# A change to a kernel

A Trainium2 kernel in raw Bass. Each change is traced through the code before it is run; then its result is given, and at the end why.

## The inputs

From the reference program:

~~~python
kernel_name = 'mk_early_fusion_embed_d1_tok_img768_r4_804004'
~~~

The reference program's inputs, by name, type and shape:

~~~text
x: float32 [64, 3, 64, 64]
x_txt: int32 [64, 77]
mask_BS_i1_0: int32 [64, 77]
pos_BS: int32 [64, 77]
mask_BS_i0_1: int32 [64, 77]
itok_BS_0_3: int32 [64, 77]
itok_BS_0_9: int32 [64, 77]
L0_tok_W: float32 [192, 768]
L0_tok_b: float32 [192]
L0_txt_W_word: float32 [30522, 192]
L0_txt_W_type: float32 [2, 192]
L0_txt_W_pos: float32 [128, 192]
L0_txt_W_match_ent: float32 [2, 192]
L0_txt_W_sf_ent: float32 [4, 192]
L0_txt_W_match_tok: float32 [2, 192]
L0_txt_W_sf_tok: float32 [4, 192]
L0_txt_W_etype: float32 [10, 192]
L0_txt_W_atype_ent: float32 [2, 192]
L0_txt_W_amatch: float32 [4, 192]
L0_txt_ln_gamma: float32 [192]
L0_txt_ln_beta: float32 [192]
L0_attn_w_qkv: float32 [192, 768]
L0_attn_temp: float32 [12, 1]
L0_attn_w_out: float32 [768, 192]
L0_attn_b_out: float32 [192]
L0_ffn_P: float32 [8, 192, 16]
L0_ffn_C: float32 [8, 64, 16]
L0_ffn_W1: float32 [8, 64, 16, 32]
L0_ffn_b1: float32 [8, 64, 32]
L0_ffn_W2: float32 [8, 64, 32, 16]
L0_ffn_b2: float32 [8, 64, 16]
L0_ffn_G1: float32 [128, 64]
L0_ffn_g1b: float32 [64]
L0_ffn_G2: float32 [64, 192]
L0_ffn_g2b: float32 [192]
~~~

## The kernel

This version passes the check below. Parts that the changes do not touch are left out, as marked.

~~~python
from contextlib import ExitStack
import numpy as np
import concourse.bass as bass
from concourse import mybir
from concourse.alu_op_type import AluOpType as ALU
ACT = mybir.ActivationFunctionType
AX = mybir.AxisListType
F32 = mybir.dt.float32
BF16 = mybir.dt.bfloat16
I32 = mybir.dt.int32
B = 64
NI, NT = 16, 77
N = NI + NT
TOK = B * N
D = 192
D1 = D - 128
KIN = 768
KC = KIN // 128
JJ = 11
TT = 112
SMALL = 26
HEADS, DH = 12, 64
INNER = HEADS * DH
CH = INNER // 128
UB = 4
UT = UB * N
ST = 124
SUB = UT // ST
UNITS = B // UB
S, R, M, H, G = 8, 16, 64, 32, 64
E = S * M
TN = 496
TILES = TOK // TN
TSUB = TN // ST
EB, KH = M // 16, H // 8
PAIRS = S // 2
BLOCKS = 2 * EB
QUADS = BLOCKS * PAIRS
ZP = [0, 0, 0, 1, 1, 2]
WP = [0, 1, 2, 0, 1, 0]
ZROWS = 6 * R + 3
SENTINEL = -3.0e38
LATE = 28200
ARENA = 38840
CHOSEN = 3.0e38
EPS_TXT, EPS_LN = 1e-12, 1e-5
DUOS = 2 * QUADS
POOL_DUOS = [d for d in range(DUOS) if d % 3 == 0]
DVE_LIST = [d for d in range(DUOS) if d not in POOL_DUOS]
RING = 7
AHEAD = 4
BIAS_AFTER = 12
OUT1_AT, OUT2_AT = 8, (11, 13)
def ring_slots():
    slots = []
    for d in range(DUOS):
        slots += [(d, 0), (d, 1)]
        for q, name in ((OUT1_AT, "f1"), (OUT2_AT[0], "f2_0"), (OUT2_AT[1], "f2_1")):
            if d == 2 * q + AHEAD + 1:
                slots.append((name, 0))
    return slots + [None] * (-len(slots) % RING)
SLOTS = ring_slots()
SLOT_OF = {x: i for i, x in enumerate(SLOTS) if x}
WRAPS = [d for d in range(DUOS) if SLOT_OF[d, 0] % RING == RING - 1]
SPLIT = [d for d in DVE_LIST if d % 2 == 0 or d in WRAPS]
DVE_GATES = len(DVE_LIST) + len(SPLIT)
def wait(eng, sem, value):
    if isinstance(value, int) and value <= 0:
        return
    eng.wait_ge(sem, value)
def dve_gated(tile, duo, piece=1):
    before = sum(1 + (d in SPLIT) for d in DVE_LIST if d < duo)
    own = 0 if duo not in DVE_LIST else 1 + piece if duo in SPLIT else 1
    return DVE_GATES * tile + before + own
def pool_gated(tile, duo):
    return len(POOL_DUOS) * tile + sum(d <= duo for d in POOL_DUOS)
def bank_of(x):
    return SLOT_OF[x] % RING
def bank_user_before(tile, x):
    at = SLOT_OF[x] - RING
    while True:
        if at < 0:
            at, tile = at + len(SLOTS), tile - 1
        user = SLOTS[at]
        if user and not (isinstance(tile, int) and tile <= 0 and isinstance(user[0], str)):
            return tile, user
        at -= RING
def first_of_half_block(duo, mine):
    return not any(d in mine for d in range(duo - duo % 8 + duo % 2, duo, 2))
def build(nc, t):
    with ExitStack() as ctx:
        def sem(name):
            return ctx.enter_context(nc.semaphore(name))
        def sb(name, shape, dt=F32):
            return ctx.enter_context(nc.sbuf_tensor(name, shape, dt))
        h0 = nc.dram_tensor("h0_scratch", (TOK, D), F32, kind="Internal").ap()
        h1d = nc.dram_tensor("h1_scratch", (TOK, D), F32, kind="Internal").ap()
        zq = nc.dram_tensor("z_parts", (3, S * R, TOK), BF16, kind="Internal").ap()
        bq = nc.dram_tensor("bias_codes", (S * R, TOK), F32, kind="Internal").ap()
        gq = nc.dram_tensor("gates", (E, TOK), F32, kind="Internal").ap()
        ident = sb("ident", [128, 128])
        w1s = sb("w1_stack", [ZROWS, E * H], BF16)
# ... lines 103 to 107 left out
        arena = sb("arena", [128, ARENA])
        class Carver:
            def __init__(self, start=0, end=ARENA):
                self.at, self.end = start, end
# ... lines 112 to 124 left out
        ring = ctx.enter_context(nc.psum_tensor("ring", [128, RING, 512], F32))
        code_bank = ctx.enter_context(nc.psum_tensor("code", [128, 512], F32))
# ... lines 127 to 223 left out
        gg = c2(ST, [SUB, E])
        ct = Carver(LATE, LATE + 3 * 1024 + 3 * 256)
        gh = ct(128, [4, UT])
        bt = ct(128, [UT])
        c3 = Carver()
        gst = c3(128, [2, PAIRS, TN])
        zst = c3(ZROWS, [2, PAIRS, TN], BF16)
        assert c3.at <= attended_end
        hid = c3(128, [2, 2, TN])
        gated = c3(128, [2, PAIRS, KH, TN])
        comb = c3(128, [TN])
        code = c3(128, [TN])
        y1 = c3(G + 1, [TN])
        bias_t = c3(128, [TN])
        h1t = c3(ST, [TSUB, D])
        outt = c3(ST, [2, TSUB, D])
        s_w = sem("weights_loaded")
        s_w1f, s_w2f, s_b2f = sem("w1_raw_loaded"), sem("w2_raw_loaded"), sem("b2_raw_loaded")
        s_const = sem("pool_constants")
# ... lines 243 to 292 left out
        s_gat, s_pg = sem("hidden_gated"), sem("hidden_gated_by_pool")
        s_code, s_comb = sem("chunk_decoded"), sem("code_copied")
        s_f1, s_y1, s_f2, s_out = sem("g1_product"), sem("g1_gelu"), sem("g2_product"), sem("out_added")
        s_h1l, s_od = sem("h1_loaded"), [sem("out_stored0"), sem("out_stored1")]
        def wait_apart(eng, *waits):
            held = [(sm, v if isinstance(v, int) else eng.to_reg(v)) for sm, v in waits]
            if any(not isinstance(v, int) for _, v in held):
                eng.wait_ge(s_const, 1)
            for sm, v in held:
                wait(eng, sm, v)
        def duo_banks(duo):
            low = bank_of((duo, 0))
            assert duo not in WRAPS
            return ring[:, low:low + 2, 0:TN]
        def duo_bank(duo, k):
            return ring[:, bank_of((duo, k)), 0:TN]
        def gt_bank(s):
            return (banks[0], banks[1], pair1[:, 1])[s]
        def chunk(s, hb, k):
            return (s * KH + k) * EB + hb
        h0_b = h0.rearrange("(b n) d -> b n d", b=B)
# ... lines 314 to 320 left out
        def units_first(ap, e):
            return ap.rearrange("p (e k m h) -> p e k h m", e=EB, k=KH, m=16)[:, e]
        def stacked(ap, e):
            return ap.rearrange("p (k h e m) -> p e k h m", e=EB, k=KH, m=16)[:, e]
# ... lines 325 to 328 left out
        def stage1_over(eng):
            eng.wait_ge(s_todma[0], 64 * 6)
            eng.wait_ge(s_todma[1], 64 * 5)
            eng.wait_ge(s_idma[0], 16 * 4)
            eng.wait_ge(s_idma[1], 16 * 4)
            eng.wait_ge(s_ws, 2)
            eng.wait_ge(s_bc, 1)
            eng.wait_ge(s_w2c, 1)
        def has(u):
            return not isinstance(u, int) or 0 <= u < UNITS
        def stage2_over(eng):
            eng.wait_ge(s_stack, 16 * 9)
            wait(eng, s_h1d, 16 * UNITS)
            wait(eng, s_zd, 48 * UNITS)
            wait(eng, s_gd, 16 * UNITS)
            wait(eng, s_bd, 16 * UNITS)
        block = ctx.enter_context(nc.Block())
        @block.sync
        def _(sp):
            sp.dma_start(widx, t["word_ids"]).then_inc(s_ix, 16)
            sp.dma_start(rowidx, t["row_index"]).then_inc(s_tl, 16)
            sp.dma_start(small_ids, t["small_ids"]).then_inc(s_tl, 16)
            sp.dma_start(pos_ids, t["pos_ids"][0:1, :].to_broadcast([128, B * NT])).then_inc(s_tl, 16)
            sp.dma_start(wpos, t["w_pos"]).then_inc(s_tl, 16)
            sp.dma_start(wsmall, t["w_small"]).then_inc(s_tl, 16)
            sp.dma_start(tgam, t["gamma"][0:1, :].to_broadcast([TT, D])).then_inc(s_tl, 16)
            sp.dma_start(tbet, t["beta"][0:1, :].to_broadcast([TT, D])).then_inc(s_tl, 16)
            sp.dma_start(wtok, t["tok_w"].rearrange("(c p) e -> p c e", p=128)).then_inc(s_xt, 16)
            sp.dma_start(tokb, t["tok_b"]).then_inc(s_xt, 16)
# ... lines 358 to 377 left out
            def store_text(jj, par):
                wait_apart(sp, (s_to, jj + 1))
                for bb in range(4):
                    dst = h0_b[16 * bb:16 * bb + 16, bass.ds(NI + 7 * jj, 7), :]
                    sp.dma_start(dst, tout[:, par, bb]).then_inc(s_todma[par], 16)
# ... lines 383 to 396 left out
            def load_x0(u):
                wait_apart(sp, (s_xn["A"], u))
                sp.dma_start(x0, h0_u[u]).then_inc(s_x0, 16)
            def load_xr(u):
                wait_apart(sp, (s_xb, u))
                sp.dma_start(xr, h0_u[u]).then_inc(s_xr, 16)
            def store_h1(u):
                wait_apart(sp, (s_h1, u + 1))
                sp.dma_start(h1_u[u], h1).then_inc(s_h1d, 16)
            def store_codes(u):
                wait_apart(sp, (s_z3, u + 1))
                for p in range(3):
                    sp.dma_start(zq[p, :, bass.ds(u * UT, UT)], zh[:, p]).then_inc(s_zd, 16)
            def store_gates(u):
                wait_apart(sp, (s_gc, SUB * (u + 1)))
                sp.dma_start(gq_w[:, :, bass.ds(u * UT, UT)], gh).then_inc(s_gd, 16)
            def store_bias(u):
                wait_apart(sp, (s_bt, u + 1))
                sp.dma_start(bq[:, bass.ds(u * UT, UT)], bt).then_inc(s_bd, 16)
# ... lines 416 to 440 left out
            def load_codes(tile, half):
                for i in range(6):
                    sp.dma_start(zst[R * i:R * i + R, half],
                                 zq_r[ZP[i], half, :, :, bass.ds(tile * TN, TN)]).then_inc(s_zl[half], 16)
            def load_gates(tile, o):
                for h in range(2):
                    sp.dma_start(gst[64 * h:64 * h + 64, o],
                                 gq_r[o, :, :, bass.ds(tile * TN, TN)]).then_inc(s_gl[o], 16)
# ... lines 449 to 458 left out
            def load_bias(tile):
                wait_apart(sp, (s_cb, tile))
                sp.dma_start(bias_t, bq[:, bass.ds(tile * TN, TN)]).then_inc(s_bl, 16)
            def load_h1(tile):
                wait_apart(sp, (s_out, TSUB // 2 * tile))
                sp.dma_start(h1t, h1_t[tile]).then_inc(s_h1l, 16)
            def store_out(tile, par):
                wait_apart(sp, (s_out, TSUB // 2 * (tile + 1)))
                sp.dma_start(out_t[tile], outt[:, par]).then_inc(s_od[par], 16)
# ... lines 468 to 471 left out
            def refill(tile, o):
                wait_apart(sp, (s_hp1, DUOS * (tile - 1) + DUOS // 2 * (o + 1)))
                load_codes(tile, o)
                last = DUOS // 2 * (o + 1) - 1
                wait_apart(sp, (s_gat, dve_gated(tile - 1, last)), (s_pg, pool_gated(tile - 1, last)))
                load_gates(tile, o)
# ... lines 478 to 494 left out
        def _(pool):
            p_ = nc.gpsimd
            p_.iota(iota_i, pattern=[[0, 1]], base=0, channel_multiplier=1).then_inc(s_const, 1)
            p_.memset(ones_row, 1.0)
            p_.memset(mhalf, -0.5).then_inc(s_const, 1)
            def gather(jj, par):
                wait_apart(pool, (s_emb, jj - 1))
                p_.tensor_copy(wnow[:, par], widx[:, bass.ds(4 * jj, 4)]).then_inc(s_wnow, 1)
                wait_apart(pool, (s_wnow, jj + 1))
                for bb in range(4):
                    p_.indirect_dma_start(
                        word[:, par, bb], None, t["w_word"],
                        bass.IndirectOffsetOnAxis(ap=wnow[:, par, bb:bb + 1], axis=0)).then_inc(s_word[par], 16)
            def text_rstd(jj):
                wait_apart(pool, (s_tmv, jj + 1))
                p_.tensor_scalar_add(tve, tmv[:, :, 1], EPS_TXT).then_inc(s_tve, 1)
                pool.wait_ge(s_tve, jj + 1)
                p_.tensor_tensor(trs, tve, mhalf, ALU.pow).then_inc(s_trs, 1)
            pool.wait_ge(s_ix, 16)
            gather(0, 0)
# ... lines 515 to 541 left out
            p_.memset(lsel, 0.0)
            p_.memset(mh2, -0.5).then_inc(s_c2, 1)
            pool.wait_ge(s_c2, 7)
            def rstd(k, u, eps):
                wait_apart(pool, (s_mv[k], u + 1), (s_xn[k], u))
                p_.tensor_scalar_add(ve[k], mv[k][:, :, 1], eps).then_inc(s_ve[k], 1)
                pool.wait_ge(s_ve[k], u + 1)
                p_.tensor_tensor(rs[k], ve[k], mh2, ALU.pow).then_inc(s_rs[k], 1)
            def z_rest(u):
                pool.wait_ge(s_z1, u + 1)
                p_.tensor_tensor(zr, zf, zh[:, 0], ALU.subtract).then_inc(s_zr, 1)
            def z_part3(u):
                pool.wait_ge(s_z2, u + 1)
                p_.tensor_tensor(zh[:, 2], zr, zh[:, 1], ALU.subtract).then_inc(s_z3, 1)
            def shift(u, s):
                pool.wait_ge(s_v8, SUB * u + s + 1)
                wait(pool, s_se, SUB * u)
                p_.tensor_tensor(sd[:, s].rearrange("p (a b) -> p a b", a=S), sc[:, s, :, 0:M],
                                 v8[:, s, :, 0:1].to_broadcast([ST, S, M]), ALU.subtract).then_inc(s_sd, 1)
            def gates(u, s):
                pool.wait_ge(s_gr, SUB * u + s + 1)
                wait(pool, s_gt, SUB * u)
                p_.tensor_tensor(gg[:, s].rearrange("p (a b) -> p a b", a=S),
                                 gu[:, s].rearrange("p (a b) -> p a b", a=S),
                                 gr[:, s].unsqueeze(2).to_broadcast([ST, S, M]), ALU.mult).then_inc(s_gg, 1)
            def w2_pi(u, c):
                pool.wait_ge(s_wpi, CH * u + c + 1)
                p_.tensor_tensor(w2pi[:, c], wpi[:, c], wv[:, c], ALU.mult).then_inc(s_w2pi, 1)
            def attended(u, c):
                if c == 0:
                    pool.wait_ge(s_na, u + 1)
                    pool.wait_ge(s_w2pi, CH * (u + 1))
                o = wpi[:, c].rearrange("p (b n) -> p b n", b=UB)
                p_.tensor_tensor(o, o, natt[:, c].unsqueeze(2).to_broadcast([128, UB, N]), ALU.mult).then_inc(s_o, 1)
            def residual_biased(u):
                pool.wait_ge(s_xr, 16 * (u + 1))
                wait(pool, s_h1, u)
                p_.tensor_tensor(xb, xr, bout.unsqueeze(1).to_broadcast([ST, SUB, D]), ALU.add).then_inc(s_xb, 1)
            def pass_pool(i):
                a, b, g = i, i - 1, i - 2
# ... lines 582 to 613 left out
                pass_pool(i)
            with pool.Fori(4, UNITS - 1) as i:
                pass_pool(i)
            for i in range(UNITS - 1, UNITS + 2):
                pass_pool(i)
            stage2_over(pool)
            pool.wait_ge(s_ones, 1)
            p_.memset(y1[G:G + 1], 1.0).then_inc(s_ones, 1)
            def gate_duo(tile, duo):
                quad, a = divmod(duo, 2)
                block, j = divmod(quad, PAIRS)
                if duo == first_pool[block // EB]:
                    pool.wait_ge(s_gl[block // EB], 32 * (tile + 1))
                if first_of_half_block(duo, POOL_DUOS):
                    wait(pool, s_code, QUADS * tile + PAIRS * (block - 2) + 2 * a + 2)
                pool.wait_ge(s_hid, DUOS * tile + duo + 1)
                p_.tensor_tensor(gated[:, block % 2, j, 2 * a:2 * a + 2], hid[:, POOL_DUOS.index(duo) % 2],
                                 gst[:, block // EB, j].unsqueeze(1).to_broadcast([128, 2, TN]),
                                 ALU.mult).then_inc(s_pg, 1)
            def add_bias(tile):
                wait_apart(pool, (s_comb, tile + 1), (s_bl, 16 * (tile + 1)))
                p_.tensor_tensor(code, comb, bias_t, ALU.add).then_inc(s_cb, 1)
            first_pool = [min(d for d in POOL_DUOS if d >= DUOS // 2 * o) for o in range(2)]
            def pool_tile(tile, first):
                for duo in POOL_DUOS:
                    gate_duo(tile, duo)
                    if duo == BIAS_AFTER and not first:
                        add_bias(tile - 1)
# ... lines 642 to 646 left out
        def _(act):
            a_ = nc.scalar
            def image(k):
                act.wait_ge(s_ips, k + 1)
                wait(act, s_idma[k % 2], 16 * (k // 2))
                a_.copy(img[:, k % 2], banks[k % 2][:, 0:D]).then_inc(s_iev, 1)
                act.wait_ge(s_iev, k + 1)
                act.dma_start(h0_b[8 * k:8 * k + 8, 0:NI, :], img[:, k % 2]).then_inc(s_idma[k % 2], 16)
            def mean_off(jj):
                act.wait_ge(s_tneg, jj + 1)
                wait(act, s_tmul, jj - 1)
                for bb in range(4):
                    last = a_.activation(tnorm[:, jj % 2, bb], emb[:, jj % 2, D * bb:D * bb + D], ACT.Identity,
                                         bias=tneg[:, bb:bb + 1])
                last.then_inc(s_xm, 1)
            def b2_placed():
                for o in range(2):
                    rows = slice(64 * o, 64 * o + 64)
                    last = a_.copy(b2p[rows, :, 16 * o:16 * o + 16], b2f[rows])
                last.then_inc(s_bc, 1)
            for jj in range(JJ):
# ... lines 668 to 683 left out
                if jj == 8:
                    act.wait_ge(s_w2f, 16 * 2 * EB * EB)
                    w2v = w2f.rearrange("p g (j o) (k r) -> p g o j k r", o=2, r=R)
                    w2o = w2p[:].rearrange("p (j o k g) c -> p g o j k c", j=PAIRS, o=2, k=KH)
# ... lines 688 to 696 left out
            def xT(k, u):
                act.wait_ge(s_tp[k], u + 1)
                a_.copy(xt0[k], banks[0][:, 0:UT])
                a_.copy(xt1[k], banks[1][0:D1, 0:UT]).then_inc(s_xt_[k], 1)
            def w_copy(u, c):
                act.wait_ge(s_wp, CH * u + c + 1)
                wait(act, s_w2pi, CH * (u - 1) + c + 1)
                src = pair0[:, c % 2, 0:UT]
                a_.copy(wv[:, c], src).then_inc(s_wv, 1)
                for b in range(UB):
                    last = a_.activation(wsq[:, c, N * b:N * b + N], src[:, N * b:N * b + N], ACT.Square,
                                         accum_out=n2[:, c, b:b + 1])
                last.then_inc(s_wsq, 1)
            def copy_bias(u):
                act.wait_ge(s_bp, u + 1)
                wait(act, s_bd, 16 * u)
                a_.copy(bt, pair1[:, 0, 0:UT]).then_inc(s_bt, 1)
            def z_copies(u):
                act.wait_ge(s_z, u + 1)
                wait(act, s_zd, 48 * u)
                wait(act, s_z3, u)
                a_.copy(zf, pair1[:, 1, 0:UT]).then_inc(s_zf, 1)
                a_.copy(zh[:, 0], pair1[:, 1, 0:UT]).then_inc(s_z1, 1)
            def z_part2(u):
                act.wait_ge(s_zr, u + 1)
                a_.copy(zh[:, 1], zr).then_inc(s_z2, 1)
            def scores_copy(u, s):
                act.wait_ge(s_sp, SUB * u + s + 1)
                wait(act, s_mr, SUB * u)
                wait(act, s_sd, SUB * u)
                a_.copy(sc[:, s, :, 0:M], banks[2][0:ST, :].rearrange("p (a b) -> p a b", a=S)).then_inc(s_sc, 1)
            def logits_exp(u):
                act.wait_ge(s_lm, u + 1)
                a_.activation(pe_, lg, ACT.Exp, bias=nmax, accum_out=psm).then_inc(s_pe, 1)
            def scores_exp(u, s):
                act.wait_ge(s_sd, SUB * u + s + 1)
                wait(act, s_gu, SUB * u)
                a_.activation(se[:, s], sd[:, s], ACT.Exp).then_inc(s_se, 1)
            def gates_copy(u, s):
                act.wait_ge(s_gt, SUB * u + s + 1)
                if s == 0:
                    wait(act, s_gd, 16 * u)
                    wait(act, s_bp, u)
                a_.copy(gh[:, :, ST * s:ST * s + ST],
                        gt_bank(s)[:, 0:4 * ST].rearrange("p (a b) -> p a b", a=4)).then_inc(s_gc, 1)
# ... lines 742 to 782 left out
            def gelu(tile, duo):
                act.wait_ge(s_hp1, DUOS * tile + duo + 1)
                to_pool = hid[:, POOL_DUOS.index(duo) % 2] if duo in POOL_DUOS else None
                if duo in POOL_DUOS:
                    wait(act, s_pg, pool_gated(tile, duo) - 2)
                if duo in WRAPS:
                    for k in range(2):
                        product = duo_bank(duo, k)
                        last = a_.activation(product if to_pool is None else to_pool[:, k], product,
                                             ACT.Gelu_apprx_tanh)
                    last.then_inc(s_hid, 1)
                else:
                    product = duo_banks(duo)
                    a_.activation(product if to_pool is None else to_pool, product,
                                  ACT.Gelu_apprx_tanh).then_inc(s_hid, 1)
            def copy_code(tile):
                act.wait_ge(s_code, QUADS * (tile + 1))
                a_.copy(comb, code_bank[:, 0:TN]).then_inc(s_comb, 1)
            def gelu_out(tile):
                act.wait_ge(s_f1, tile + 1)
                a_.activation(y1[0:G], ring[0:G, bank_of(("f1", 0)), 0:TN], ACT.Gelu_apprx_tanh,
                              bias=g1b[:]).then_inc(s_y1, 1)
            def tile_act(tile, first):
                for duo in range(DUOS):
                    gelu(tile, duo)
                    if not first:
                        if duo == 9:
                            copy_code(tile - 1)
                        if duo == 2 * OUT1_AT + 5:
                            gelu_out(tile - 1)
            tile_act(0, True)
            with act.Fori(1, TILES) as tile:
                tile_act(tile, False)
            copy_code(TILES - 1)
            gelu_out(TILES - 1)
        @block.vector
        def _(dve):
            v_ = nc.vector
# ... lines 821 to 832 left out
            def onehots(jj, par):
                wait(dve, s_tps, jj - 1)
                v_.tensor_scalar(ohp[:, par].rearrange("p a b -> p (a b)"), pos_ids[:, bass.ds(jj * 448, 448)],
                                 iota_f, None, ALU.is_equal)
                v_.tensor_scalar(ohs[:, par].rearrange("p a b -> p (a b)"), small_ids[:, bass.ds(jj * 448, 448)],
                                 rowidx, None, ALU.is_equal).then_inc(s_oh, 1)
            def scaled(jj, par):
                dve.wait_ge(s_xm, jj + 1)
                dve.wait_ge(s_trs, jj + 1)
                for bb in range(4):
                    last = v_.scalar_tensor_tensor(out=tmul[:, bb], in0=tnorm[:, par, bb], scalar=trs[:, bb:bb + 1],
                                                   in1=tgam, op0=ALU.mult, op1=ALU.mult)
                last.then_inc(s_tmul, 1)
            def shifted(jj, par):
                dve.wait_ge(s_tmul, jj + 1)
                wait(dve, s_todma[par], use_count(jj, par))
                v_.tensor_tensor(tout[:, par], tmul, tbet.unsqueeze(1).to_broadcast([TT, 4, D]),
                                 ALU.add).then_inc(s_to, 1)
            def use_count(jj, par):
                if isinstance(jj, int):
                    return 64 * (jj // 2)
                return 32 * (jj - par)
            def text_step(jj, par):
# ... lines 856 to 878 left out
                dve.wait_ge(s_tmv, jj + 1)
                v_.tensor_scalar(tneg, tmv[:, :, 0], -1.0, None, ALU.mult).then_inc(s_tneg, 1)
            onehots(0, 0)
            for jj in range(3):
# ... lines 883 to 905 left out
            def bn_stats(k, u, src):
                for s in range(SUB):
                    last = v_.bn_stats(st[k][:, s], src[:, s])
                last.then_inc(s_st[k], 1)
            def bn_aggr(k, u):
                wait_apart(dve, (s_st[k], u + 1))
                for s in range(SUB):
                    last = v_.bn_aggr(mv[k][:, s], st[k][:, s])
                last.then_inc(s_mv[k], 1)
            def norm(k, u, src, s):
                if s == 0:
                    dve.wait_ge(s_rs[k], u + 1)
                    wait(dve, s_tp[k], u)
                one = v_.tensor_scalar(xn[k][:, s], src[:, s], mv[k][:, s, 0:1], rs[k][:, s:s + 1],
                                       ALU.subtract, ALU.mult)
                if s == SUB - 1:
                    one.then_inc(s_xn[k], 1)
            def top8(u, s):
                n = SUB * u + s
                wait_apart(dve, (s_sc, n + 1), (s_sd, SUB * u))
                for g in range(S):
                    last = v_.max(v8[:, s, g], sc[:, s, g, 0:M])
                last.then_inc(s_v8, 1)
            def top4(u, s):
                dve.wait_ge(s_v8, SUB * u + s + 1)
                v_.tensor_copy(v4[:, s, :, 0:4], v8[:, s, :, 0:4]).then_inc(s_v4, 1)
            def mark(u, s):
                wait_apart(dve, (s_v4, SUB * u + s + 1))
                for g in range(S):
                    last = v_.match_replace(mr[:, s, g], v4[:, s, g], sc[:, s, g], CHOSEN)
                last.then_inc(s_mr, 1)
            def raw(u, s):
                n = SUB * u + s
                dve.wait_ge(s_se, n + 1)
                dve.wait_ge(s_mr, n + 1)
                wait(dve, s_gg, SUB * u)
                v_.scalar_tensor_tensor(out=gu[:, s].rearrange("p (a b) -> p a b", a=S), in0=mr[:, s, :, 0:M],
                                        scalar=CHOSEN, in1=se[:, s].rearrange("p (a b) -> p a b", a=S),
                                        op0=ALU.is_equal, op1=ALU.mult).then_inc(s_gu, 1)
            def raw_sum(u, s):
                dve.wait_ge(s_gu, SUB * u + s + 1)
                v_.tensor_reduce(gs[:, s], gu[:, s].rearrange("p (a b) -> p a b", a=S), AX.X, ALU.add).then_inc(s_gs, 1)
            def raw_recip(u, s):
                dve.wait_ge(s_gs, SUB * u + s + 1)
                v_.reciprocal(gr[:, s], gs[:, s]).then_inc(s_gr, 1)
            def pi_recip(u):
                dve.wait_ge(s_pe, u + 1)
                v_.reciprocal(prc, psm).then_inc(s_pr, 1)
            def pi_made(u):
                dve.wait_ge(s_pr, u + 1)
                v_.tensor_scalar(pi[:, 0:N], pe_, prc, None, ALU.mult).then_inc(s_pi, 1)
            def pi_sum(u):
                dve.wait_ge(s_pi, u + 1)
                v_.tensor_reduce(pss, pi[:, 0:N], AX.X, ALU.add).then_inc(s_ps, 1)
            def pi_sum_eps(u):
                dve.wait_ge(s_ps, u + 1)
                v_.tensor_scalar(pse, pss, 1e-8, None, ALU.add).then_inc(s_pse, 1)
            def pi_complete(u):
                dve.wait_ge(s_pse, u + 1)
                v_.reciprocal(pi[:, N:N + 1], pse).then_inc(s_pix, 1)
            def w_pi(u, c):
                dve.wait_ge(s_pb, CH * u + c + 1)
                pb = pair0[:, c % 2, 0:UB * (N + 1)].rearrange("p (b n) -> p b n", b=UB)
                v_.tensor_tensor(wpi[:, c].rearrange("p (b n) -> p b n", b=UB),
                                 wv[:, c].rearrange("p (b n) -> p b n", b=UB), pb[:, :, 0:N],
                                 ALU.mult).then_inc(s_wpi, 1)
                v_.tensor_copy(rsc[:, c], pb[:, :, N]).then_inc(s_rsc, 1)
            def attn_dots(u, c):
                dve.wait_ge(s_w2pi, CH * u + c + 1)
                v_.tensor_reduce(dots[:, c], w2pi[:, c].rearrange("p (b n) -> p b n", b=UB), AX.X,
                                 ALU.add).then_inc(s_dt, 1)
            def neg_attn(u):
                dve.wait_ge(s_dt, CH * (u + 1))
                dve.wait_ge(s_rsc, CH * (u + 1))
                v_.tensor_tensor(dsc, dots, rsc, ALU.mult).then_inc(s_ds, 1)
                dve.wait_ge(s_ds, u + 1)
                v_.tensor_scalar(dmi, dsc, -1.0, -1.0, ALU.mult, ALU.add).then_inc(s_dm, 1)
                dve.wait_ge(s_dm, u + 1)
                v_.reciprocal(natt, dmi).then_inc(s_na, 1)
            def norms_floored(u):
                dve.wait_ge(s_wsq, CH * (u + 1))
                v_.tensor_scalar(n2m, n2, 1e-24, None, ALU.max).then_inc(s_nm, 1)
            def norms_inverted(u):
                dve.wait_ge(s_nm, u + 1)
                v_.reciprocal(inv, n2m).then_inc(s_inv, 1)
            def head_weights(u):
                dve.wait_ge(s_inv, u + 1)
                for b in range(UB):
                    last = v_.tensor_tensor(lsel[:, b, :, 0:HEADS], maskh,
                                            inv[:, :, b:b + 1].to_broadcast([128, CH, HEADS]), ALU.mult)
                last.then_inc(s_L, 1)
            def logits_max(u):
                dve.wait_ge(s_lg, u + 1)
                v_.tensor_scalar(lg, pair1[:, 0, 0:N], tempc, None, ALU.mult).then_inc(s_lt, 1)
                dve.wait_ge(s_lt, u + 1)
                v_.tensor_reduce(nmax, lg, AX.X, ALU.max, negate=True).then_inc(s_lm, 1)
            def residual(u, half):
                if half == 0:
                    dve.wait_ge(s_hp, u + 1)
                    dve.wait_ge(s_xb, u + 1)
                    wait(dve, s_h1d, 16 * u)
                    v_.tensor_tensor(h1[:, 0:2], banks[3][0:ST, 0:2 * D].rearrange("p (a b) -> p a b", a=2),
                                     xb[:, 0:2], ALU.add)
                else:
                    v_.tensor_tensor(h1[:, 2], banks[2][0:ST, 0:D], xb[:, 2], ALU.add).then_inc(s_h1, 1)
            def pass_dve(i):
# ... lines 1012 to 1021 left out
                if has(g) and not has(b):
                    v_.memset(zst[96:ZROWS], 1.0).then_inc(s_ones, 1)
                if has(b):
                    w_pi(b, 2)
# ... lines 1026 to 1088 left out
            for s in range(SUB):
                norm("A", 0, x0, s)
            for i in range(4):
                pass_dve(i)
            with dve.Fori(4, UNITS - 1) as i:
                pass_dve(i)
            for i in range(UNITS - 1, UNITS + 2):
                pass_dve(i)
            stage2_over(dve)
            first_dve = [min(d for d in DVE_LIST if d >= DUOS // 2 * o) for o in range(2)]
            def gate_duo(tile, duo):
                quad, a = divmod(duo, 2)
                block, j = divmod(quad, PAIRS)
                if duo == first_dve[block // EB]:
                    dve.wait_ge(s_gl[block // EB], 32 * (tile + 1))
                if first_of_half_block(duo, DVE_LIST):
                    wait(dve, s_code, QUADS * tile + PAIRS * (block - 2) + 2 * a + 2)
                dve.wait_ge(s_hid, DUOS * tile + duo + 1)
                if duo in SPLIT:
                    for k in range(2):
                        v_.tensor_tensor(gated[:, block % 2, j, 2 * a + k], duo_bank(duo, k),
                                         gst[:, block // EB, j], ALU.mult).then_inc(s_gat, 1)
                else:
                    v_.tensor_tensor(gated[:, block % 2, j, 2 * a:2 * a + 2], duo_banks(duo),
                                     gst[:, block // EB, j].unsqueeze(1).to_broadcast([128, 2, TN]),
                                     ALU.mult).then_inc(s_gat, 1)
            def add_out(tile, half, par):
                dve.wait_ge(s_f2, 2 * tile + half + 1)
                if half == 0:
                    dve.wait_ge(s_h1l, 16 * (tile + 1))
                    if isinstance(tile, int):
                        dve.wait_ge(s_od[par], 16 * (tile // 2 + 1))
                    else:
                        wait(dve, s_od[par], 8 * (tile - par) + 16)
                v_.tensor_tensor(outt[:, par, 2 * half:2 * half + 2],
                                 ring[0:ST, bank_of((f"f2_{half}", 0)), 0:2 * D].rearrange("p (a b) -> p a b", a=2),
                                 h1t[:, 2 * half:2 * half + 2], ALU.add).then_inc(s_out, 1)
            def tile_dve(tile, par, first):
                for duo in range(DUOS):
                    if duo not in POOL_DUOS:
                        gate_duo(tile, duo)
                    if not first:
                        for half in range(2):
                            if duo == 2 * OUT2_AT[half] + 3:
                                add_out(tile - 1, half, 1 - par)
            tile_dve(0, 0, True)
            with dve.Fori(0, (TILES - 2) // 2) as i:
                for k in range(2):
                    tile_dve(2 * i + 1 + k, 1 - k, False)
            tile_dve(TILES - 1, 1, False)
            add_out(TILES - 1, 0, 1)
            add_out(TILES - 1, 1, 1)
        @block.tensor
        def _(pe):
            t_ = nc.tensor
            def image(k):
                wait(pe, s_iev, k - 1)
                for c in range(KC):
                    t_.matmul(banks[k % 2][:, 0:D], xt[:, c, 128 * k:128 * k + 128], wtok[:, c],
                              start=(c == 0), stop=False)
                t_.matmul(banks[k % 2][:, 0:D], ones_row, tokb, start=False, stop=True).then_inc(s_ips, 1)
            def tables(jj, par):
                pe.wait_ge(s_oh, jj + 1)
                wait(pe, s_emb, jj - 1)
                for bb in range(4):
                    o = (pair0, pair1)[par][0:TT, bb // 2, D * (bb % 2):D * (bb % 2) + D]
                    t_.matmul(o, ohp[:, par, bb], wpos, start=True, stop=False)
                    last = t_.matmul(o, ohs[:, par, bb], wsmall, start=False, stop=True)
                last.then_inc(s_tps, 1)
# ... lines 1158 to 1174 left out
            def transposes(k, u, other_done):
                pe.wait_ge(s_xn[k], u + 1)
                wait(pe, *other_done)
                for s in range(SUB):
                    t_.transpose(banks[0][:, ST * s:ST * s + ST], xn[k][:, s, 0:128], ident[0:ST, 0:ST])
                    last = t_.transpose(banks[1][0:D1, ST * s:ST * s + ST], xn[k][:, s, 128:D],
                                        ident[0:ST, 0:ST])
                last.then_inc(s_tp[k], 1)
            def w_product(u, c):
                if c == 0:
                    pe.wait_ge(s_xt_["A"], u + 1)
                if c < 2:
                    wait(pe, s_rsc, CH * (u - 1) + 5 + c)
                else:
                    wait(pe, s_wsq, CH * u + c - 1)
                o = pair0[:, c % 2, 0:UT]
                t_.matmul(o, wq0[:, 128 * c:128 * c + 128], xt0["A"], start=True, stop=False)
                t_.matmul(o, wq1[:, 128 * c:128 * c + 128], xt1["A"], start=False, stop=True).then_inc(s_wp, 1)
            def bias(u):
                pe.wait_ge(s_gc, SUB * (u + 1))
                wait(pe, s_lt, u + 3 if has(u + 2) else UNITS)
                for j in range(PAIRS):
                    mm = t_.matmul(pair1[32 * j:32 * j + 32, 0, 0:UT], b2p[:, j], gh[:, j], start=True, stop=True)
                mm.then_inc(s_bp, 1)
            def z_product(u):
                pe.wait_ge(s_xt_["G"], u + 1)
                wait(pe, s_gc, SUB * u)
                t_.matmul(pair1[:, 1, 0:UT], pz0, xt0["G"], start=True, stop=False)
                t_.matmul(pair1[:, 1, 0:UT], pz1, xt1["G"], start=False, stop=True).then_inc(s_z, 1)
            def scores(u, s):
                if s == 0:
                    pe.wait_ge(s_zf, u + 1)
                    pe.wait_ge(s_h1, u + 1)
                wait(pe, s_sc, SUB * u + s)
                t_.matmul(banks[2][0:ST, :], zf[:, ST * s:ST * s + ST], cbd, start=True, stop=True).then_inc(s_sp, 1)
            def logits(u):
                pe.wait_ge(s_L, u + 1)
                wait(pe, s_bt, u - 2)
                for b in range(UB):
                    for c in range(CH):
                        last = t_.matmul(pair1[32 * b:32 * b + 32, 0, 0:N], lsel[:, b, c],
                                         wsq[:, c, N * b:N * b + N], start=(c == 0), stop=(c == CH - 1))
                last.then_inc(s_lg, 1)
            def spread_pi(u, c):
                pe.wait_ge(s_pix, u + 1)
                if c < 2:
                    pe.wait_ge(s_wsq, CH * u + 5 + c)
                else:
                    wait(pe, s_rsc, CH * u + c - 1)
                for b in range(UB):
                    last = t_.matmul(pair0[:, c % 2, (N + 1) * b:(N + 1) * (b + 1)], headsel[:, b, c],
                                     pi, start=True, stop=True)
                last.then_inc(s_pb, 1)
            def gates_transposed(u, s):
                pe.wait_ge(s_z1, u + 1)
                pe.wait_ge(s_gg, SUB * u + s + 1)
                for q in range(4):
                    last = t_.transpose(gt_bank(s)[:, ST * q:ST * q + ST], gg[:, s, 128 * q:128 * q + 128],
                                        ident[0:ST, 0:ST])
                last.then_inc(s_gt, 1)
# ... lines 1235 to 1295 left out
            pe.wait_ge(s_w, 64)
            def bank_free(tile, x):
                before, (user, piece) = bank_user_before(tile, x)
                if user == "f1":
                    wait(pe, s_y1, before)
                elif user == "f2_0":
                    wait(pe, s_out, 2 * before - 1)
                elif user == "f2_1":
                    wait(pe, s_out, 2 * before)
                elif user in POOL_DUOS:
                    wait(pe, s_hid, DUOS * before + user + 1)
                else:
                    wait(pe, s_gat, dve_gated(before, user, piece))
            def hidden(tile, duo):
                quad, a = divmod(duo, 2)
                block, j = divmod(quad, PAIRS)
                o, hb = divmod(block, EB)
                if duo % (DUOS // 2) == 0:
                    pe.wait_ge(s_zl[o], 96 * (tile + 1))
                for k in range(2):
                    bank_free(tile, (duo, k))
                    x = chunk(2 * j + o, hb, 2 * a + k) * 128
                    mm = t_.matmul(duo_bank(duo, k), w1s[:, x:x + 128], zst[:, o, j],
                                   start=True, stop=True)
                mm.then_inc(s_hp1, 1)
            def decode(tile, block, k):
                if k % 2 == 0:
                    needed = 2 * (PAIRS * block + PAIRS - 1) + k // 2
                    pe.wait_ge(s_gat, dve_gated(tile, needed))
                    pe.wait_ge(s_pg, pool_gated(tile, needed))
                if k == 0 and block == 0:
                    wait(pe, s_comb, tile)
                o, eb = divmod(block, EB)
                for j in range(PAIRS):
                    mm = t_.matmul(code_bank[32 * j:32 * j + 32, 0:TN], w2p[:, chunk(2 * j + o, eb, k)],
                                   gated[:, block % 2, j, k], start=(block == 0 and k == 0),
                                   stop=(block == BLOCKS - 1 and k == KH - 1), skip_group_check=True)
                mm.then_inc(s_code, 1)
            def out1(tile, during):
                if during is not None:
                    bank_free(during, ("f1", 0))
                pe.wait_ge(s_cb, tile + 1)
                pe.wait_ge(s_h1l, 16 * (tile + 1))
                t_.matmul(ring[0:G, bank_of(("f1", 0)), 0:TN], g1w[:], code, start=True, stop=True).then_inc(s_f1, 1)
            def out2(tile, half, during):
                at = (f"f2_{half}", 0)
                if during is not None:
                    bank_free(during, at)
                pe.wait_ge(s_y1, tile + 1)
                for k in range(2):
                    x = ST * (2 * half + k)
                    mm = t_.matmul(ring[0:ST, bank_of(at), D * k:D * k + D], y1[:, x:x + ST], g2w[:],
                                   start=True, stop=True)
                mm.then_inc(s_f2, 1)
            def tile_pe(tile, first, last):
                def hidden_ahead(quad, ahead):
                    duo = 2 * quad + ahead
                    if duo < DUOS:
                        hidden(tile, duo)
                    elif not last:
                        hidden(tile + 1, duo - DUOS)
                def decode_next(quad):
                    block, k = divmod(quad - PAIRS, KH)
                    if block >= 0:
                        decode(tile, block, k)
                    elif not first:
                        decode(tile - 1, BLOCKS - 1, k)
                for quad in range(QUADS):
                    hidden_ahead(quad, AHEAD)
                    hidden_ahead(quad, AHEAD + 1)
                    decode_next(quad)
                    if not first:
                        if quad == OUT1_AT:
                            out1(tile - 1, tile)
                        for half in range(2):
                            if quad == OUT2_AT[half]:
                                out2(tile - 1, half, tile)
            for duo in range(AHEAD):
                hidden(0, duo)
            tile_pe(0, True, False)
            with pe.Fori(1, TILES - 1) as tile:
                tile_pe(tile, False, False)
            tile_pe(TILES - 1, False, True)
            for k in range(KH):
                decode(TILES - 1, BLOCKS - 1, k)
            out1(TILES - 1, None)
            out2(TILES - 1, 0, None)
            out2(TILES - 1, 1, None)
def kernel(**inputs):
    import concourse.bacc as bacc
    from concourse.bass_utils import run_bass_kernel_spmd as run
    a = {k: np.ascontiguousarray(v) for k, v in inputs.items()}
    def ids(x):
        return x.reshape(4, 16, 11, 7).transpose(2, 0, 1, 3)
# ... lines 1390 to 1425 left out
    for name, v in arrays.items():
        v = np.ascontiguousarray(v)
        feed["in_" + name] = v
        t[name] = nc.dram_tensor("in_" + name, v.shape, mybir.dt.from_np(v.dtype), kind="ExternalInput").ap()
    t["out"] = nc.dram_tensor("out_h", (B, N, D), F32, kind="ExternalOutput").ap()
# ... lines 1431 to 1434 left out
~~~

## The check

Each version is built for the chip and then run in the instruction-level simulator with its race detector on. The run must end, and the outputs must be finite and agree with the reference within bounds. A version can fail by a data race, a semaphore race, a deadlock, NaN or inf, wrong values, a read of memory that it has not written, or a refusal by the build. The simulator fills memory that was never written with NaN and refuses most reads of bytes that still belong to an earlier tile.

## Change 1, to the kernel above

~~~diff
--- before.py
+++ after.py
@@ -45,33 +45,32 @@
 CHOSEN = 3.0e38
 EPS_TXT, EPS_LN = 1e-12, 1e-5
 DUOS = 2 * QUADS
-POOL_DUOS = [d for d in range(DUOS) if d % 3 == 0]
-DVE_LIST = [d for d in range(DUOS) if d not in POOL_DUOS]
+POOL_DUOS = [d for d in range(DUOS) if d % 11 in (1, 4, 7, 9)]
+DVE_DUOS = [d for d in range(DUOS) if d not in POOL_DUOS]
 RING = 7
-AHEAD = 4
-BIAS_AFTER = 12
-OUT1_AT, OUT2_AT = 8, (11, 13)
+LAG = 4
+SPACES = 8
+COPY_AFTER = 7
+BIAS_AFTER = min(d for d in POOL_DUOS if d > COPY_AFTER)
+OUT1_AT, OUT2_AT = 21, (27, 31)
 def ring_slots():
     slots = []
     for d in range(DUOS):
         slots += [(d, 0), (d, 1)]
-        for q, name in ((OUT1_AT, "f1"), (OUT2_AT[0], "f2_0"), (OUT2_AT[1], "f2_1")):
-            if d == 2 * q + AHEAD + 1:
+        for at, name in ((OUT1_AT, "f1"), (OUT2_AT[0], "f2_0"), (OUT2_AT[1], "f2_1")):
+            if d == at:
                 slots.append((name, 0))
     return slots + [None] * (-len(slots) % RING)
 SLOTS = ring_slots()
 SLOT_OF = {x: i for i, x in enumerate(SLOTS) if x}
 WRAPS = [d for d in range(DUOS) if SLOT_OF[d, 0] % RING == RING - 1]
-SPLIT = [d for d in DVE_LIST if d % 2 == 0 or d in WRAPS]
-DVE_GATES = len(DVE_LIST) + len(SPLIT)
 def wait(eng, sem, value):
     if isinstance(value, int) and value <= 0:
         return
     eng.wait_ge(sem, value)
 def dve_gated(tile, duo, piece=1):
-    before = sum(1 + (d in SPLIT) for d in DVE_LIST if d < duo)
-    own = 0 if duo not in DVE_LIST else 1 + piece if duo in SPLIT else 1
-    return DVE_GATES * tile + before + own
+    before = sum(d < duo for d in DVE_DUOS)
+    return 2 * (len(DVE_DUOS) * tile + before) + (1 + piece if duo in DVE_DUOS else 0)
 def pool_gated(tile, duo):
     return len(POOL_DUOS) * tile + sum(d <= duo for d in POOL_DUOS)
 def bank_of(x):
@@ -85,8 +84,12 @@
         if user and not (isinstance(tile, int) and tile <= 0 and isinstance(user[0], str)):
             return tile, user
         at -= RING
-def first_of_half_block(duo, mine):
-    return not any(d in mine for d in range(duo - duo % 8 + duo % 2, duo, 2))
+def first_of_quad(duo, mine):
+    return duo % 2 == 0 or duo - 1 not in mine
+def parts(duo):
+    quad = duo // 2
+    block, k = divmod(quad, KH)
+    return quad, block, k, 2 * (duo % 2)
 def build(nc, t):
     with ExitStack() as ctx:
         def sem(name):
@@ -230,7 +233,7 @@
         zst = c3(ZROWS, [2, PAIRS, TN], BF16)
         assert c3.at <= attended_end
         hid = c3(128, [2, 2, TN])
-        gated = c3(128, [2, PAIRS, KH, TN])
+        gated = c3(128, [SPACES, PAIRS, TN])
         comb = c3(128, [TN])
         code = c3(128, [TN])
         y1 = c3(G + 1, [TN])
@@ -620,16 +623,14 @@
             pool.wait_ge(s_ones, 1)
             p_.memset(y1[G:G + 1], 1.0).then_inc(s_ones, 1)
             def gate_duo(tile, duo):
-                quad, a = divmod(duo, 2)
-                block, j = divmod(quad, PAIRS)
+                quad, block, k, j = parts(duo)
                 if duo == first_pool[block // EB]:
                     pool.wait_ge(s_gl[block // EB], 32 * (tile + 1))
-                if first_of_half_block(duo, POOL_DUOS):
-                    wait(pool, s_code, QUADS * tile + PAIRS * (block - 2) + 2 * a + 2)
+                if first_of_quad(duo, POOL_DUOS):
+                    wait(pool, s_code, QUADS * tile + quad - SPACES + 1)
                 pool.wait_ge(s_hid, DUOS * tile + duo + 1)
-                p_.tensor_tensor(gated[:, block % 2, j, 2 * a:2 * a + 2], hid[:, POOL_DUOS.index(duo) % 2],
-                                 gst[:, block // EB, j].unsqueeze(1).to_broadcast([128, 2, TN]),
-                                 ALU.mult).then_inc(s_pg, 1)
+                p_.tensor_tensor(gated[:, quad % SPACES, j:j + 2], hid[:, POOL_DUOS.index(duo) % 2],
+                                 gst[:, block // EB, j:j + 2], ALU.mult).then_inc(s_pg, 1)
             def add_bias(tile):
                 wait_apart(pool, (s_comb, tile + 1), (s_bl, 16 * (tile + 1)))
                 p_.tensor_tensor(code, comb, bias_t, ALU.add).then_inc(s_cb, 1)
@@ -806,9 +807,9 @@
                 for duo in range(DUOS):
                     gelu(tile, duo)
                     if not first:
-                        if duo == 9:
+                        if duo == COPY_AFTER:
                             copy_code(tile - 1)
-                        if duo == 2 * OUT1_AT + 5:
+                        if duo == OUT1_AT:
                             gelu_out(tile - 1)
             tile_act(0, True)
             with act.Fori(1, TILES) as tile:
@@ -1095,23 +1096,17 @@
             for i in range(UNITS - 1, UNITS + 2):
                 pass_dve(i)
             stage2_over(dve)
-            first_dve = [min(d for d in DVE_LIST if d >= DUOS // 2 * o) for o in range(2)]
+            first_dve = [min(d for d in DVE_DUOS if d >= DUOS // 2 * o) for o in range(2)]
             def gate_duo(tile, duo):
-                quad, a = divmod(duo, 2)
-                block, j = divmod(quad, PAIRS)
+                quad, block, k, j = parts(duo)
                 if duo == first_dve[block // EB]:
                     dve.wait_ge(s_gl[block // EB], 32 * (tile + 1))
-                if first_of_half_block(duo, DVE_LIST):
-                    wait(dve, s_code, QUADS * tile + PAIRS * (block - 2) + 2 * a + 2)
+                if first_of_quad(duo, DVE_DUOS):
+                    wait(dve, s_code, QUADS * tile + quad - SPACES + 1)
                 dve.wait_ge(s_hid, DUOS * tile + duo + 1)
-                if duo in SPLIT:
-                    for k in range(2):
-                        v_.tensor_tensor(gated[:, block % 2, j, 2 * a + k], duo_bank(duo, k),
-                                         gst[:, block // EB, j], ALU.mult).then_inc(s_gat, 1)
-                else:
-                    v_.tensor_tensor(gated[:, block % 2, j, 2 * a:2 * a + 2], duo_banks(duo),
-                                     gst[:, block // EB, j].unsqueeze(1).to_broadcast([128, 2, TN]),
-                                     ALU.mult).then_inc(s_gat, 1)
+                for p in range(2):
+                    v_.tensor_tensor(gated[:, quad % SPACES, j + p], duo_bank(duo, p),
+                                     gst[:, block // EB, j + p], ALU.mult).then_inc(s_gat, 1)
             def add_out(tile, half, par):
                 dve.wait_ge(s_f2, 2 * tile + half + 1)
                 if half == 0:
@@ -1129,7 +1124,7 @@
                         gate_duo(tile, duo)
                     if not first:
                         for half in range(2):
-                            if duo == 2 * OUT2_AT[half] + 3:
+                            if duo == OUT2_AT[half]:
                                 add_out(tile - 1, half, 1 - par)
             tile_dve(0, 0, True)
             with dve.Fori(0, (TILES - 2) // 2) as i:
@@ -1307,29 +1302,27 @@
                 else:
                     wait(pe, s_gat, dve_gated(before, user, piece))
             def hidden(tile, duo):
-                quad, a = divmod(duo, 2)
-                block, j = divmod(quad, PAIRS)
-                o, hb = divmod(block, EB)
+                quad, block, k, j = parts(duo)
+                o, eb = divmod(block, EB)
                 if duo % (DUOS // 2) == 0:
                     pe.wait_ge(s_zl[o], 96 * (tile + 1))
-                for k in range(2):
-                    bank_free(tile, (duo, k))
-                    x = chunk(2 * j + o, hb, 2 * a + k) * 128
-                    mm = t_.matmul(duo_bank(duo, k), w1s[:, x:x + 128], zst[:, o, j],
+                for p in range(2):
+                    bank_free(tile, (duo, p))
+                    x = chunk(2 * (j + p) + o, eb, k) * 128
+                    mm = t_.matmul(duo_bank(duo, p), w1s[:, x:x + 128], zst[:, o, j + p],
                                    start=True, stop=True)
                 mm.then_inc(s_hp1, 1)
-            def decode(tile, block, k):
-                if k % 2 == 0:
-                    needed = 2 * (PAIRS * block + PAIRS - 1) + k // 2
-                    pe.wait_ge(s_gat, dve_gated(tile, needed))
-                    pe.wait_ge(s_pg, pool_gated(tile, needed))
-                if k == 0 and block == 0:
+            def decode(tile, quad):
+                pe.wait_ge(s_gat, dve_gated(tile, 2 * quad + 1))
+                pe.wait_ge(s_pg, pool_gated(tile, 2 * quad + 1))
+                if quad == 0:
                     wait(pe, s_comb, tile)
+                block, k = divmod(quad, KH)
                 o, eb = divmod(block, EB)
                 for j in range(PAIRS):
                     mm = t_.matmul(code_bank[32 * j:32 * j + 32, 0:TN], w2p[:, chunk(2 * j + o, eb, k)],
-                                   gated[:, block % 2, j, k], start=(block == 0 and k == 0),
-                                   stop=(block == BLOCKS - 1 and k == KH - 1), skip_group_check=True)
+                                   gated[:, quad % SPACES, j], start=(quad == 0), stop=(quad == QUADS - 1),
+                                   skip_group_check=True)
                 mm.then_inc(s_code, 1)
             def out1(tile, during):
                 if during is not None:
@@ -1347,37 +1340,25 @@
                     mm = t_.matmul(ring[0:ST, bank_of(at), D * k:D * k + D], y1[:, x:x + ST], g2w[:],
                                    start=True, stop=True)
                 mm.then_inc(s_f2, 1)
-            def tile_pe(tile, first, last):
-                def hidden_ahead(quad, ahead):
-                    duo = 2 * quad + ahead
-                    if duo < DUOS:
+            def tile_pe(tile, first):
+                for quad in range(QUADS):
+                    for duo in (2 * quad, 2 * quad + 1):
                         hidden(tile, duo)
-                    elif not last:
-                        hidden(tile + 1, duo - DUOS)
-                def decode_next(quad):
-                    block, k = divmod(quad - PAIRS, KH)
-                    if block >= 0:
-                        decode(tile, block, k)
+                        if not first:
+                            if duo == OUT1_AT:
+                                out1(tile - 1, tile)
+                            for half in range(2):
+                                if duo == OUT2_AT[half]:
+                                    out2(tile - 1, half, tile)
+                    if quad >= LAG:
+                        decode(tile, quad - LAG)
                     elif not first:
-                        decode(tile - 1, BLOCKS - 1, k)
-                for quad in range(QUADS):
-                    hidden_ahead(quad, AHEAD)
-                    hidden_ahead(quad, AHEAD + 1)
-                    decode_next(quad)
-                    if not first:
-                        if quad == OUT1_AT:
-                            out1(tile - 1, tile)
-                        for half in range(2):
-                            if quad == OUT2_AT[half]:
-                                out2(tile - 1, half, tile)
-            for duo in range(AHEAD):
-                hidden(0, duo)
-            tile_pe(0, True, False)
-            with pe.Fori(1, TILES - 1) as tile:
-                tile_pe(tile, False, False)
-            tile_pe(TILES - 1, False, True)
-            for k in range(KH):
-                decode(TILES - 1, BLOCKS - 1, k)
+                        decode(tile - 1, quad - LAG + QUADS)
+            tile_pe(0, True)
+            with pe.Fori(1, TILES) as tile:
+                tile_pe(tile, False)
+            for quad in range(QUADS - LAG, QUADS):
+                decode(TILES - 1, quad)
             out1(TILES - 1, None)
             out2(TILES - 1, 0, None)
             out2(TILES - 1, 1, None)
~~~

### Trace

1. The diff, in order.
 - Constants: `POOL_DUOS` becomes `d % 11 in (1, 4, 7, 9)`; `DVE_DUOS` replaces `DVE_LIST`; `LAG`, `SPACES`, `COPY_AFTER` are new; `BIAS_AFTER`, `OUT1_AT`, `OUT2_AT` move. `ring_slots` places f1 and f2 by duo, and `SPLIT` goes.
 - `dve_gated` counts two increments per DVE duo on `s_gat`. `first_of_quad` and `parts` are new; a duo is now two pairs j of one k.
 - `gated` becomes `[SPACES, PAIRS, TN]`.
 - Pool `gate_duo`: new indices of `gated` and `gst`, new `s_code` wait.
 - ACT: `copy_code` after duo 7, `gelu_out` after duo 21. `gelu` is untouched.
 - DVE `gate_duo`: two pieces always; `add_out` after duos 27 and 31.
 - PE: `hidden`, `decode` per quad, and `tile_pe` with lag 4.

2. Sizes. EB = 4, KH = 4, PAIRS = 4, BLOCKS = 8, QUADS = 32, DUOS = 64, TILES = 12. `gated` held 2*4*4*496 and now holds 8*4*496, the same number, so the arena does not grow. The Pool operands `gated[:, q, j:j+2]`, `hid[:, x]` and `gst[:, o, j:j+2]` are all [128, 2, 496] in SBUF, which GpSimd may touch; DVE takes one PSUM and one SBUF input.

3. The ring. Duos 0 to 21 sit at slots 2d and 2d+1, f1 at 44, duo 27 at 55 and 56, f2_0 at 57, duo 31 at 64 and 65, f2_1 at 66. From duo 32 a duo sits at 2d+3, so duo 63 is at 129 and 130. Two `None` pad to 133 = 7*19. Slot 51 (duo 25) follows f1 and waits `s_y1 >= tile`, which `gelu_out(tile - 1)` supplies after gelu 21. Slot 64 (duo 31) follows f2_0 and waits `s_out >= 2*tile - 1`; DVE adds it after gate 27, which precedes gate 31. Slot 73 (duo 35) follows f2_1 and waits `2*tile`, met after gate 31. No cycle stands here.

4. `gated` reuse. Can a gate overwrite a space that PE still reads? Quad q uses q % 8; the wait is `QUADS * tile + quad - SPACES + 1`. At tile 0, quad 8 it is 1, i.e. decode of quad 0 done. At tile 1, quad 0 it is 25, i.e. tile 0's quad 24 decoded, and 24 % 8 = 0. At tile 11, quad 31 it is 376 = 352 + 24, quad 23 decoded. `first_of_quad` makes each engine wait at its first duo of a quad: an odd duo skips only if the even one is its own. This one is covered.

5. Decode. It waits `dve_gated(tile, 2*quad + 1)` and `pool_gated(tile, 2*quad + 1)`. For quad 0, duo 0 is DVE's and duo 1 Pool's: `s_gat` 2 and `s_pg` 1. For quad 2, duo 4 is Pool's and duo 5 DVE's: DVE duos before 5 are 0, 2, 3, so 8; `s_pg` 2. Right. Could lag 4 hang? Gate q needs decode q-8, issued after hidden q-4, while hidden q needs gates about two quads back. The order closes. At the tile edge, decode of quad 31 of tile-1 is issued after hidden 7, and `copy_code` waits for it after gelu 7; Pool adds the bias after duo 9. PE's `out1` at duo 21 comes later. No loop.

6. `hid`, whose writer was not edited. ACT writes `hid[:, POOL_DUOS.index(duo) % 2]` after `wait(act, s_pg, pool_gated(tile, duo) - 2)`. Pool reads the same expression. The wait leaves one Pool duo outstanding, so successive Pool duos must alternate slots, including from one tile to the next. How many Pool duos are there? Residues 1, 4, 7, 9 over 0 to 54 give 20; then 56, 59, 62. That makes 23, where `d % 3 == 0` gave 22. With 22 the last index is 21 (slot 1) and the next tile starts at slot 0. With 23 the last index is 22 (slot 0), and duo 1 of the next tile has index 0, slot 0 again.

7. The numbers at tile 1, duo 1. `pool_gated(1, 1)` = 23 + 1 = 24, less 2 is 22. `s_pg >= 22` says indices 0 to 21 of tile 0 are done. Index 22, duo 62 of tile 0, reads `hid[:, 0]` and may be running or not yet begun. ACT then writes `hid[:, 0]`.

8. Does another path order that read before the write? ACT's other wait in `gelu(1, 1)` is `s_hp1 >= 66`, PE's hidden duo 1 of tile 1.
 - PE's slot 2 (duo 1, piece 0) follows slot 128, duo 62 piece 1; 62 is Pool's, so `bank_free` waits `s_hid >= 63`. That is ACT's own gelu, not Pool's gate.
 - Slot 3 follows slot 129, duo 63 piece 0: `s_gat` only. Slots 0 and 1 follow duo 61 piece 1 (`s_gat`) and duo 62 piece 0 (`s_hid`).
 - DVE's gate of 63 waits `s_hid` and, since 62 is not its own, `s_code` = 31 - 8 + 1 = 24, quad 23, needing Pool only through duo 47.
 - PE's last decode before hidden duo 1 of tile 1 is quad 27 of tile 0, needing Pool through duo 55. Quad 31's decode, the first to need Pool's duo 62, is issued after hidden 7.
 - ACT's `copy_code` comes after gelu 7, too late as well.
 - `gelu(1, 0)` is DVE's duo and has no `s_pg` wait.
 Nothing carries Pool's completion of duo 62 to ACT before the write.

9. Is it a real overlap? The Trainium skill (architecture page) says the engines run in parallel with their own streams and synchronize only through semaphores. The Pool read of 992 elements per partition competes with gelus 63, 0 and 1. The pair is unordered at every tile edge, 11 times, inside the `Fori` too. If ACT wins, Pool multiplies the wrong tile's hidden values, which would be finite but wrong.

10. The remaining places. `refill` waits `pool_gated(tile - 1, 31)` and `(…, 63)`, 12 and 23, and `dve_gated` through the same duo, so `gst` is safe. `first_pool` is [1, 34] and `first_dve` [0, 32]. `zst` by half matches `s_hp1` at 32 and 64. `chunk` names the same e, k and s in `hidden` and `decode`. The order of SP's calls is left out (pass_sp and after), so SP's queue is not judged.

11. Weighing. Spaces, ring, lag and counts hold. The odd count of Pool duos breaks the two-slot rotation of `hid` at each tile edge: ACT's write for duo 1 and Pool's read for duo 62 have no ordering. It holds on every schedule as an unordered pair, so the race detector should report it before wrong values are compared. The forecast is a data race.

Verdict before the run: it fails with a data race (chance of passing: 4 in 100).

### Result

The version failed with a data race.

~~~text
RaceCondition: Single-core race (core 0)
WRITE(arena) without proper synchronization with prior op READ(arena) which is Pool instruction #518, but this WRITE is only synchronized with Pool instructions through #517.
Prior Instruction I-1269 :  PL TensorTensor wait:S[hidden_gelu]>=63 out=[dt.float32@arena_set+21824:[[38840, 128], [1, 992]]] in=[dt.float32@arena_set+5952:[[38840, 128], [1, 992]], dt.float32@arena_set+1984:[[38840, 128], [1, 992]]] op=AluOpType.mult  update:S[hidden_gated_by_pool]++1
Current Instruction I-2258 : ACT Activation wait:S[hidden_gated_by_pool]>=R[Activation_tmp_2255] out=[dt.float32@arena_set+5952:[[38840, 128], [1, 992]]] in=[dt.float32@ring_set+1024:[[3584, 128], [512, 2], [1, 496]], 0, 1, 0] func=ActivationFunctionType.Gelu_apprx_tanh  update:S[hidden_gelu]++1
~~~

## Trying a fix

Steps 6 to 8 found it: `hidden_gelu>=63` marks Pool's read for duo 62 of tile 0, #518; the ACT write at the same offset 5952 is covered only through #517. Index 0 must wait for one more Pool count, because 23 is odd.

~~~diff
--- before.py
+++ after.py
@@ -786,5 +786,6 @@
                 to_pool = hid[:, POOL_DUOS.index(duo) % 2] if duo in POOL_DUOS else None
                 if duo in POOL_DUOS:
-                    wait(act, s_pg, pool_gated(tile, duo) - 2)
+                    pending = 1 if duo == POOL_DUOS[0] and len(POOL_DUOS) % 2 else 2
+                    wait(act, s_pg, pool_gated(tile, duo) - pending)
                 if duo in WRAPS:
                     for k in range(2):
~~~

At tile 1, duo 1 the wait becomes 24 - 1 = 23, so duo 62 has been read; duo 4 still waits 23, enough for slot 1. Tile 0 skips the wait. Pool's duo 62 needs gelu 62 and decode of quad 23, both issued earlier, so no cycle arises. The new risk is small: a second fault in the ring, the bias copy or the left-out order of SP could have been hidden by the first. Chance of passing: 88 in 100.

The patched version passed the check.

The run confirms the cure under the simulator's race detector (not run on a chip): at index 0 ACT waits for every Pool gate of the tile before. It keeps the new Pool list whole. It gives up the overlap of Pool's gate of duo 62 with ACT's gelu of the next tile's duo 1, which one shared slot cannot allow.

## Why change 1 failed

The rule: a wait of `pool_gated(tile, duo) - 2` is sound for two slots of `hid` only if successive Pool duos alternate slots, across the tile edge as well. It comes from the unchanged line in `gelu`, together with an index that restarts at 0 in every tile. Before the change the list `d % 3 == 0` had 22 members, an even number, and that protected these lines.

A chip is exposed too (not run): the Trainium skill says engines run in parallel, synchronized only by semaphores, and nothing else carries duo 62's completion to ACT before that write.

The trace in hindsight. The forecast of a data race was right. Step 6 decided it, by counting 23 Pool duos against 22; step 7's wait of 22 and step 8's search for another path hold as well. Step 3 slips once: "met after gate 31". 31 % 11 is 9, so duo 31 is Pool's and DVE has no gate 31; the two `add_out` calls come in DVE's trips for duos 27 and 31, the latter with gate 30 as its last gate. The ring conclusion is unaffected. Step 10 leaves SP's call order unjudged because it is left out; the patched version, which differs only in ACT's wait, passed, so the check sees no further fault.

To carry over. When a list that feeds a `% 2` buffer rotation changes length and restarts every tile, check that its length is a multiple of the slot count, or that the wait covers the last-to-first step.
